# A change to a kernel

A Trainium2 kernel in raw Bass. Each change is traced through the code before it is run; then its result is given, and at the end why.

## The inputs

From the reference program:

~~~python
kernel_name = 'mk_vit_tower_postln_d2_tok_img768_r4_66b065'
~~~

The reference program's inputs, by name, type and shape:

~~~text
x: float32 [32, 3, 84, 84]
L0_tok_conv_w: float32 [192, 3, 16, 16]
L0_tok_conv_b: float32 [192]
L0_tok_pos_table: float32 [1024, 192]
L0_attn_Wq: float32 [192, 48]
L0_attn_Wkv: float32 [192, 384]
L0_attn_Wproj: float32 [192, 192]
L0_attn_bproj: float32 [192]
L0_ffn_Wg: float32 [192, 8]
L0_ffn_W1: float32 [8, 192, 768]
L0_ffn_b1: float32 [8, 768]
L0_ffn_W2: float32 [8, 768, 192]
L0_ffn_b2: float32 [8, 192]
L1_attn_Wq: float32 [192, 384]
L1_attn_Wk: float32 [192, 384]
L1_attn_Wv: float32 [192, 192]
L1_attn_lambda_p: float32 [12, 1, 1]
L1_attn_Wo: float32 [192, 192]
L1_attn_bo: float32 [192]
L1_ffn_Wg: float32 [8, 192]
L1_ffn_bg: float32 [8]
L1_ffn_Wqkv: float32 [576, 192]
L1_ffn_bqkv: float32 [576]
L1_ffn_Wproj: float32 [192, 192]
L1_ffn_bproj: float32 [192]
L1_ffn_A: float32 [8, 16, 192]
L1_ffn_ba: float32 [8, 16]
L1_ffn_Bm: float32 [8, 576, 16]
L1_ffn_bb: float32 [8, 576]
~~~

## The kernel

This version passes the check below. Parts that the changes do not touch are left out, as marked.

~~~python
from contextlib import ExitStack
import concourse.bass as bass
from concourse import mybir
F32 = mybir.dt.float32
F32R = mybir.dt.float32r
I32 = mybir.dt.int32
ALU = mybir.AluOpType
ACT = mybir.ActivationFunctionType
AX = mybir.AxisListType
B, CIN, IMG, PATCH = 32, 3, 84, 16
SIDE = 32
NB = IMG // PATCH
N = NB * NB
T = B * N
C = 192
CA, CB = 128, C - 128
KP = CIN * PATCH * PATCH
KCH = KP // 128
TT = (T + 127) // 128
TP = TT * 128
PAIRS = (TT + 1) // 2
IG = 4
G = B // IG
GT = IG * N
HALF = T // 2
EPS = 1e-5
E, HID = 8, 768
HC = HID // 128
TOPK = 2
PICKS = TOPK * TT
NBLK = (TOPK * T - E) // 128 + E
NDYN = NBLK - E
THR = (T - 1) // 128
WBUF, XBUF, YBUF = 4, 4, 3
TAILR = 80
WCOLS = HID + HC * C
H0, D0 = 8, 24
HG0 = H0 // 2
CH = HG0 * D0
KV = 2 * 128 + C
H1, D1 = 12, 16
HQ = 4
R = 16
ADAPT = 2.0
CONSTS = [("ident", 128), ("mask1", HQ), ("expert_rows", 128), ("iota8", E)]
MOEC = [("tri", 128), ("every", 128), ("iota128", 128), ("thr", THR), ("before", (E + 1) * E * THR), ("over", E),
# ... lines 47 to 52 left out
def rows(t):
    return min(128, T - 128 * t)
def view(ap, dims):
    return bass.AP(tensor=ap.tensor, offset=ap.offset, ap=[list(ap.ap[0])] + [list(d) for d in dims])
def build(nc, io):
    with ExitStack() as ctx:
        def sb(name, shape, dt=F32, scope=ctx):
            return scope.enter_context(nc.sbuf_tensor(name, shape, dt))
        def sem(name):
            return ctx.enter_context(nc.semaphore(name))
        ps = ctx.enter_context(nc.psum_tensor("ps", [128, 8, 512], F32))
# ... lines 64 to 66 left out
        def col(pack, cols, name, r0=0, r1=None):
            at = 0
            for n, width in cols:
                if n == name:
                    return pack[r0:r1 if r1 else pack.shape[0], at:at + width]
                at += width
            raise KeyError(name)
        ident = col(consts, CONSTS, "ident")
        head_mask1 = col(consts, CONSTS, "mask1")
        expert_rows = col(consts, CONSTS, "expert_rows", 0, 104)
        iota8 = col(consts, CONSTS, "iota8")
        moec = sb("moec", [128, sum(w for _, w in MOEC)])
        tri, every, iota128 = (col(moec, MOEC, n) for n in ("tri", "every", "iota128"))
        thresholds, before, over_base = (col(moec, MOEC, n) for n in ("thr", "before", "over"))
        iota_blk, ids, spare_row = (col(moec, MOEC, n) for n in ("iota_blk", "ids", "spare_row"))
        wkv0a, wkv0b = col(w0a, W0A, "wkv0"), col(w0b, W0B, "wkv0")
# ... lines 83 to 89 left out
        wo1a, wo1b = col(w1a, W1A, "wo1"), col(w1b, W1B, "wo1", 0, CB + 1)
        lam_raw = col(w1a, W1A, "lam")
        wg2b = col(w1b, W1B, "wg2", 0, CB + 1)
        wa2a, wa2b = col(w1a, W1A, "wa2"), col(w1b, W1B, "wa2", 0, CB + 1)
        wqkva, wqkvb = col(w1a, W1A, "wqkv"), col(w1b, W1B, "wqkv")
        wbm = col(w1a, W1A, "wbm")
        at_v = sum(w for _, w in W1A[:6]) + 2 * C
        wvg2a = w1a[:, at_v:at_v + C + E]
        wp2a, wp2b = col(w1a, W1A, "wp2"), col(w1b, W1B, "wp2", 0, CB + 1)
        lam_exp = sb("lam_exp", [128, H1])
        lam = sb("lam", [128, 2, 3, HQ])
        neg_half = sb("neg_half", [128, TT])
        x_tok = sb("x_tok", [128, TT, C])
        h_tok = sb("h_tok", [128, TT, C])
        stats = sb("stats", [128, TT, 6])
        mv = sb("mv", [128, TT, 2])
        veps = sb("veps", [128, TT])
        rstd = sb("rstd", [128, TT])
        xa = sb("xa", [CA, TP])
        xb = sb("xb", [CB + 1, TP])
        xpa = sb("xpa", [CA, 32 * B])
        xpb = sb("xpb", [104, 32 * B])
        gate_w = sb("gate_w", [128, 8, G, E])
        gate_s = sb("gate_s", [128, 6, G])
        gates = sb("gates", [128, G, E])
# ... lines 115 to 123 left out
        a0T = sb("a0T", [128, 16, 128], scope=early)
        early.close()
        late = ExitStack()
        v_bd = sb("v_bd", [128, B, 3, 64], scope=late)
        p1 = sb("p1", [128, 2, 3, HQ, 32], scope=late)
        ob = sb("ob", [CB + 1, T], scope=late)
        hwT = sb("hwT", [128, 32 * B], scope=late)
        with ExitStack() as moe:
            sb("below_wqk", [128, 2624], scope=moe)
            wqk_hi = sb("wqk_hi", [128, 4 * C], F32R, scope=moe)
            wqk_lo = sb("wqk_lo", [128, 4 * C], F32R, scope=moe)
            wqk_tail = sb("wqk_tail", [128, 4 * C], F32R, scope=moe)
        s1 = sb("s1", [128, 2, 24, N], scope=late)
        e1 = sb("e1", [128, 2, 24, N], scope=late)
        st1 = sb("st1", [128, 2, 4, 24], scope=late)
        p1T = sb("p1T", [128, 2, 3, 128], scope=late)
        oa = sb("oa", [CA, T], scope=late)
        sb("beside_wqk", [128, 4 * C], scope=late)
        qT = sb("qT", [128, 3, T + 8], scope=late)
        late.close()
        sb("region_one", [128, 16120])
        ffn = ExitStack()
        w1t = sb("w1t", [128, WBUF, WCOLS], scope=ffn)
        w1u = sb("w1u", [TAILR, WBUF, HID], scope=ffn)
        with ExitStack() as first:
            pat = sb("pat", [128, KCH, T + C], scope=first)
            pos_sel = sb("pos_sel", [N + 1, C + T], scope=first)
            posb, sel = pos_sel[:, 0:C], pos_sel[:, C:]
        over_cmp = sb("over_cmp", [128, E * THR], scope=ffn)
# ... lines 153 to 157 left out
        pick_at = sb("pick_at", [128, 2, PICKS], scope=ffn)
        slots = sb("slots", [128, 3, PICKS], I32, scope=ffn)
        in_row = sb("in_row", [128, PICKS, 128], F32R, scope=ffn)
        in_blk = sb("in_blk", [128, PICKS, NBLK], scope=ffn)
# ... lines 162 to 217 left out
        picks_ready, ranks_ready = sem("picks_ready"), sem("ranks_ready")
        onehot_ready, ids_ready = sem("onehot_ready"), sem("ids_ready")
        from_ready, to_ready, expert_ready = sem("from_ready"), sem("to_ready"), sem("expert_ready")
        blk_gate_ready, slot_gate_ready, slot_gate_done = sem("blk_gate_ready"), sem("slot_gate_ready"), sem("slot_gate_done")
        xs_turned, xg_done = sem("xs_turned"), sem("xg_done")
        z_ready, hid_done = sem("z_ready"), sem("hid_done")
        y_ready, ys_done, b2_done = sem("y_ready"), sem("ys_done"), sem("b2_done")
        y2_half = sem("y2_half")
        wqk_cast, wqk_split = sem("wqk_cast"), sem("wqk_split")
        lam_ready = sem("lam_ready")
        v_ready, v_act, v_dve = sem("v_ready"), sem("v_act"), sem("v_dve")
        qk_ready, qk_act, qk_dve = sem("qk_ready"), sem("qk_act"), sem("qk_dve")
        s1_ready, s1_shifted, s1_exp = sem("s1_ready"), sem("s1_shifted"), sem("s1_exp")
        p1_ready, p1T_ready, p1T_done = sem("p1_ready"), sem("p1T_ready"), sem("p1T_done")
        o1_ready, o1_done = sem("o1_ready"), sem("o1_done")
        ce_ready, ha_ready, ha_done, hw_done = sem("ce_ready"), sem("ha_ready"), sem("ha_done"), sem("hw_done")
        def wait(eng, s, value):
            if not isinstance(value, int) or value > 0:
                eng.wait_ge(s, value)
        def tok_bank(first, t):
            return ps[0:rows(t), first + t // 2, (t % 2) * C:(t % 2) * C + C]
        def spread(dst, src, j):
            whole = 512 // N
            cut = 512 - whole * N
            if j == 0:
                return [(view(dst[:, 0:1], [[32, whole], [1, N]]), view(src[:, 0:1], [[N, whole], [1, N]])),
                        (dst[:, 32 * whole:32 * whole + cut], src[:, whole * N:512])]
            rest = N - cut
            return [(dst[:, 32 * whole + cut:32 * whole + N], src[:, 0:rest]),
                    (view(dst[:, 32 * (whole + 1):32 * (whole + 1) + 1], [[32, B - whole - 1], [1, N]]),
                     view(src[:, rest:rest + 1], [[N, B - whole - 1], [1, N]]))]
        def dense(x):
            return x.rearrange("p (b n) -> p b n", n=N)
        def unpadded(x):
            return view(x[:, 0:1], [[32, B], [1, N]])
        QK_ORDER = [("q", 0), ("k", 0), ("q", 1), ("k", 1), ("k", 2), ("q", 2)]
        def adapted(n):
            return view(hwT[:, 512 * n:512 * n + 1], [[32, B // 2], [1, N]])
        def z_bank(j):
            return 2 * (j % 2)
        XT_BANK, Y_BANK = [4, 5], [6, 7]
        B2_AFTER = {1 + p: p for p in range(PAIRS)}
        def y_uses(j):
            return j + sum(b < j for b in B2_AFTER)
        Y_ENDS = {y_uses(j): (ys_done, j + 1) for j in range(NBLK)} | {y_uses(j) + 1: (b2_done, p + 1) for j, p in B2_AFTER.items()}
        def queries_out(quad):
            par, a = quad // 2, quad % 2
            r = slice(32 * quad, 32 * quad + 32)
            return (q0[r, par, a, :, :].rearrange("p (n b) t -> p n b t", n=2),
                    view(ps[r, 4, N * par:N * par + 1], [[512, 2], [2 * N, B // 4], [1, N]]))
        def heads_out(h, r):
            return (s0[32 * h:32 * h + 32, r % 2].rearrange("p (j i) e -> p j i e", i=IG),
                    view(ps[32 * h:32 * h + 32, 0, D0 * h:D0 * h + 1], [[CH, 4], [512, IG], [1, D0]]))
# ... lines 271 to 286 left out
        def _(sp):
            def load(dst, src, s):
                sp.dma_start(dst, src).then_inc(s, 16)
                return 16
            for k in range(KCH):
# ... lines 292 to 297 left out
            def load_block(j, e):
                b = j % WBUF
                if j >= WBUF:
                    sp.wait_ge(y_ready, y_uses(j - WBUF) + 1)
                load(w1t[:, b, :], io["wt"][e], w_in[b])
                load(w1u[:, b, :], io["wu"][e], w_in[b])
# ... lines 304 to 330 left out
        def _(pool):
            count = {}
            def fill(ap, value, s):
                pool.memset(ap, value).then_inc(s, 1)
                count[s] = count.get(s, 0) + 1
                pool.wait_ge(s, count[s])
# ... lines 337 to 346 left out
            def rsqrt(layer):
                for pair in range(PAIRS):
                    ts = slice(2 * pair, min(2 * pair + 2, TT))
                    pool.wait_ge(veps_ready, PAIRS * layer + pair + 1)
                    pool.tensor_tensor(rstd[:, ts], veps[:, ts], neg_half[:, ts], ALU.pow).then_inc(rstd_ready, 1)
                    pool.wait_ge(rstd_ready, PAIRS * layer + pair + 1)
# ... lines 353 to 360 left out
            pool.wait_ge(wqk_cast, 2)
            pool.tensor_tensor(wqk_lo[:, :], wqk1a, wqk_hi[:, :].bitcast(F32), ALU.subtract).then_inc(wqk_split, 1)
            pool.wait_ge(wqk_split, 1)
            pool.tensor_tensor(wqk_tail[CB:128, :], wqk1b, wqk_tail[0:CB, :].bitcast(F32), ALU.subtract).then_inc(wqk_split, 1)
            pool.wait_ge(wqk_split, 2)
            def gather(j):
                b = j % XBUF
                if j >= XBUF:
                    pool.wait_ge(xs_turned, j - XBUF + 1)
                pool.indirect_dma_start(xs[:, b, :], None, io["x_rows"], bass.IndirectOffsetOnAxis(from_row[:, j:j + 1], 0)).then_inc(gathered[b], 16)
            def scatter(j):
                b = j % YBUF
                pool.wait_ge(ys_done, j + 1)
                pool.indirect_dma_start(io["y_rows"], bass.IndirectOffsetOnAxis(to_row[:, j:j + 1], 0), ys[:, b, :], None).then_inc(scattered[b], 16)
# ... lines 375 to 392 left out
        PREP = 10
        PROJ_BANKS = [6, 7, 6, 7]
        def last_group(t):
            return (128 * t + rows(t) - 1) // GT
        @block.tensor
        def _(pe):
            def keep_busy(bank, n, width=128):
                for _ in range(n):
                    pe.matmul(ps[:, bank, 0:width], ident, w1a[:, 0:width] if width > 128 else ident, start=True, stop=True)
            def to_channels(layer, first):
                spare = {0: None, 1: [7] * 4, 2: [3, 3, 3, 0], 3: [4] * 4}[layer]
                for t in range(TT):
                    n = rows(t)
                    at = 128 * (t % 4)
                    if layer and t % 2 == 0:
                        keep_busy(spare[t // 2], 2)
                    if layer:
                        pe.wait_ge(x_ready, (layer - 1) * TT + t + 1)
                    else:
                        pe.wait_ge([x0_dve, x0_act][(t // 2) % 2], t // 4 + 1)
                    pe.transpose(ps[:, first + t // 4, at:at + n], x_tok[0:n, t, 0:CA], ident[0:n, 0:n])
                    pe.transpose(ps[:, first + 2 + t // 4, at:at + n], x_tok[0:n, t, CB:C], ident[0:n, 0:n]).then_inc(xT_ready, 1)
            def padded(x, g):
                return x[:, 128 * g:128 * g + 128]
            def half_of(x, n):
                return view(x[:, 32 * (B // 2) * n:32 * (B // 2) * n + 1], [[32, B // 2], [1, N]])
# ... lines 419 to 424 left out
            for t in range(TT):
                pe.matmul(tok_bank(0, t), sel[:, 128 * t:128 * t + rows(t)], posb,
                          start=False, stop=True, skip_group_check=True).then_inc(conv_done, 1)
            to_channels(0, 4)
            pe.wait_ge(w0_in, 32)
# ... lines 430 to 442 left out
            def turn_a0(r):
                pe.wait_ge(a0_ready, r + 1)
                wait(pe, a0T_done, r - 1)
                for j in range(4):
                    mm = pe.transpose(ps[:, 4 + r % 2, 128 * j:128 * j + 128],
                                      a0[:, r % 2, j // 2, 2 * (j % 2):2 * (j % 2) + 2, :, :], ident)
                mm.then_inc(a0T_ready, 1)
            def keys_by_values(r):
                wait(pe, s0_act, r)
                wait(pe, s0_dve, r)
                for gg in range(2):
                    g = 2 * r + gg
                    for a in range(2):
                        at = CH * (2 * gg + a)
                        for i in range(IG):
                            image = slice(32 * i, 32 * i + N)
                            mm = pe.matmul(ps[:, i, at:at + CH], kv0[image, g, 128 * a:128 * a + 128],
                                           kv0[image, g, 256 + CH * a:256 + CH * a + CH], start=True, stop=True)
                mm.then_inc(s0_ready, 1)
# ... lines 462 to 483 left out
            def project_bias(ts):
                for t in ts:
                    pe.matmul(tok_bank(2, t), xb[CB:CB + 1, 0:rows(t)], bp0, start=(t % 2 == 0), stop=False, skip_group_check=True)
# ... lines 487 to 504 left out
            for t in range(TT):
                if t in (0, 4):
                    pe.wait_ge(xa_done, 3 if t == 0 else 4)
                    pe.wait_ge(xb_done, 3 if t == 0 else 4)
                cols = slice(128 * t, 128 * t + 128)
                pe.matmul(ps[:, 4, E * t:E * t + E], xa[:, cols], wg0a, start=True, stop=False)
                mm = pe.matmul(ps[:, 4, E * t:E * t + E], xb[:, cols], wg0b, start=False, stop=True)
            mm.then_inc(logits_ready, 1)
            def split_product(banks, w_hi, w_lo, w_tail):
                halves = [(ps[:, banks + n, 0:HALF], slice(n * HALF, (n + 1) * HALF)) for n in range(2)]
                for out, tok in halves:
                    pe.matmul(out, w_hi, x_hi[:, tok], start=True, stop=False)
                    pe.matmul(out, w_hi, x_lo[:, tok], start=False, stop=False)
                    pe.matmul(out, w_lo, x_hi[:, tok], start=False, stop=False)
                    pe.matmul(out, w_tail, xt_hi[:, tok], start=False, stop=False)
                for out, tok in halves:
                    mm = pe.matmul(out, w_tail[0:CB + 1], xt_lo[:, tok], start=False, stop=True)
                return mm
            pe.wait_ge(moec_in, 16)
            pe.wait_ge(picks_ready, 1)
            M = lambda t, n: gate_w[0:n, 6, t, :]
# ... lines 526 to 549 left out
            def turn_rows(j):
                pe.wait_ge(gathered[j % XBUF], 16 * (j // XBUF + 1))
                wait(pe, xg_done, 2 * (j - 1))
                bank = XT_BANK[j % 2]
                pe.transpose(ps[:, bank, 0:128], xs[:, j % XBUF, 0:CA], ident)
                pe.transpose(ps[:, bank, 128:256], xs[:, j % XBUF, CB:C], ident).then_inc(xs_turned, 1)
            def block_in(j):
                b = j % WBUF
                pe.wait_ge(xg_done, 2 * (j + 1))
                pe.wait_ge(w_in[b], 32 * (j // WBUF + 1))
                if j == 0:
                    pe.wait_ge(gT_done, 1)
                wait(pe, hid_done, j - 1)
                for k in range(HC):
                    out = ps[:, z_bank(j) + k // 4, 128 * (k % 4):128 * (k % 4) + 128]
                    pe.matmul(out, w1t[:, b, 128 * k:128 * k + 128], xga[:, j % 2, :], start=True, stop=False)
                    mm = pe.matmul(out, w1u[0:CB + 1, b, 128 * k:128 * k + 128], xgb[:, j % 2, :], start=False, stop=True)
                mm.then_inc(z_ready, 1)
            def block_out(j):
                b, use = j % WBUF, y_uses(j)
                pe.wait_ge(hid_done, j + 1)
                if j == 0:
                    pe.wait_ge(to_ready, 1)
                    pe.wait_ge(slot_gate_done, 1)
                if use >= 2:
                    pe.wait_ge(*Y_ENDS[use - 2])
                for k in range(HC):
                    mm = pe.matmul(ps[:, Y_BANK[use % 2], 0:C], hid[:, j % 2, 128 * k:128 * k + 128], w1t[:, b, HID + C * k:HID + C * k + C],
                                   start=(k == 0), stop=(k == HC - 1))
                mm.then_inc(y_ready, 1)
            def bias_out(p, use):
                pe.wait_ge(*Y_ENDS[use - 2])
                for t in range(2 * p, min(2 * p + 2, TT)):
                    mm = pe.matmul(ps[0:rows(t), Y_BANK[use % 2], C * (t % 2):C * (t % 2) + C], gatesT[:, 128 * t:128 * t + rows(t)], b2r,
                                   start=(t % 2 == 0), stop=True, skip_group_check=True)
                mm.then_inc(y_ready, 1)
# ... lines 586 to 596 left out
            def values(gs, terms, start, stop):
                for g in gs:
                    for n, (x, w) in enumerate(terms):
                        mm = pe.matmul(ps[:, 4 + g // 2, 256 * (g % 2):256 * (g % 2) + C], padded(x, g), w,
                                       start=(start and n == 0 and g % 2 == 0), stop=(stop and n == len(terms) - 1), skip_group_check=True)
                return mm
            def query_or_key(n_job, m, terms, start, stop):
                for n in range(2):
                    for j, (w, x) in enumerate(terms):
                        mm = pe.matmul(ps[0:m, 2 * (n_job % 2) + n, 0:HALF], w, half_of(x, n),
                                       start=(start and j == 0), stop=(stop and j == len(terms) - 1))
                return mm
            def attention(call, slots, wa, wb):
                pe.wait_ge(qk_act, QK_JOBS[call])
                pe.wait_ge(qk_dve, QK_JOBS[call])
                pe.wait_ge(v_act, call + 1)
                pe.wait_ge(v_dve, call + 1)
                def scores(g):
                    for bank, slot, row, stack in slots:
                        for i in range(IG):
                            tok = GT * g + N * i
                            keys = k_bd[row:row + 64, stack, :, tok:tok + N]
                            mm = pe.matmul(ps[32 * i:32 * i + 32, 2 * (g % 2) + bank, 4 * N * slot:4 * N * slot + 4 * N],
                                           qT[row:row + 64, stack, tok:tok + 32], keys, start=True, stop=True)
                    mm.then_inc(s1_ready, 1)
                def turn(g):
                    n = G * call + g
                    pe.wait_ge(p1_ready, n + 1)
                    if g >= 1:
                        pe.wait_ge(p1T_done, n)
                    for b in range(3):
                        mm = pe.transpose(ps[:, 4, 128 * b:128 * b + 128], p1[:, g % 2, b, :, :], ident[:, :])
                    mm.then_inc(p1T_ready, 1)
                def times_v(g):
                    n = G * call + g
                    pe.wait_ge(p1T_done, n + 1)
                    if g >= 1:
                        pe.wait_ge(o1_done, n)
                    for b in range(3):
                        for i in range(IG):
                            rr = 64 * (b % 2)
                            col = (128 if b == 2 else 0) + N * i
                            mm = pe.matmul(ps[rr:rr + 64, 5, col:col + N], v_bd[:, IG * g + i, b, :],
                                           p1T[:, g % 2, b, 32 * i:32 * i + N], start=True, stop=True)
                    mm.then_inc(o1_ready, 1)
                def project(t):
                    pe.wait_ge(o1_done, G * call + last_group(t) + 1)
                    if t >= 4 and t % 2 == 0:
                        pe.wait_ge(summed, PAIRS * (2 + call) + t // 2 - 1)
                    cols = slice(128 * t, 128 * t + rows(t))
                    out = ps[0:rows(t), PROJ_BANKS[t // 2], (t % 2) * C:(t % 2) * C + C]
                    pe.matmul(out, oa[:, cols], wa, start=True, stop=False)
                    pe.matmul(out, ob[:, cols], wb, start=False, stop=True).then_inc(proj_ready, 1)
                for step in range(G + 3):
                    if 2 <= step < G + 2:
                        pe.wait_ge(s1_shifted, G * call + step - 1)
                    if 0 < step < G + 2:
                        keep_busy(2 * (step % 2), 2, 384)
                    if step < G:
                        scores(step)
                    if 2 <= step <= G + 1:
                        turn(step - 2)
                    if step >= 3:
                        times_v(step - 3)
                    for t in range(TT):
                        if last_group(t) + 4 == step:
                            project(t)
                for t in range(TT):
                    if last_group(t) + 4 > G + 2:
                        project(t)
            QK_JOBS = [6, 9]
            to_channels(2, 4)
            pe.wait_ge(xa_done, 6)
            pe.wait_ge(xb_done, 6)
            pe.wait_ge(summed, 8)
            pe.wait_ge(wlate_in, 32)
            pe.wait_ge(vbd_zero, 8)
            values(range(G), [(xpa, wv1a), (xpb[0:CB + 1], wv1b)], True, True).then_inc(v_ready, 1)
            pe.wait_ge(wqk_split, 2)
            pe.wait_ge(x_split, 2)
            pe.wait_ge(x_twice, 1)
            for n_job, (kind, stack) in enumerate(QK_ORDER):
                at = (2 * C if kind == "k" else 0) + 128 * stack
                cols = slice(at, at + 128)
                if n_job >= 2:
# ... lines 682 to 689 left out
            def at_group(g, c0, c1):
                return ps[:, 4 + g // 2, 256 * (g % 2) + c0:256 * (g % 2) + c1]
            for g in range(G):
                pe.matmul(at_group(g, 0, C + E), padded(xpa, g), wvg2a, start=(g % 2 == 0), stop=False, skip_group_check=True)
                mm = pe.matmul(at_group(g, C, C + E), padded(xpb[0:CB + 1], g), wg2b, start=False, stop=True, skip_group_check=True)
            mm.then_inc(logits_ready, 1)
            for n in range(2):
# ... lines 697 to 699 left out
            def first_term(n_job):
                c0, m = jobs[n_job]
                query_or_key(n_job, m, [(wqkva[:, c0:c0 + m], xpa)], True, False)
            def second_term(n_job):
                c0, m = jobs[n_job]
                query_or_key(n_job, m, [(wqkvb[:, c0:c0 + m], xpb)], False, False)
            def last_term(n_job):
                c0, m = jobs[n_job]
                query_or_key(n_job, m, [(wbm[:, c0:c0 + m], hwT)], False, True).then_inc(qk_ready, 1)
# ... lines 709 to 733 left out
        def _(act):
            def copy(out, in_):
                return act.activation(out, in_, ACT.Copy)
            def channels_out(layer, first):
                for j in range(2):
                    act.wait_ge(xT_ready, layer * TT + (4 if j == 0 else TT))
                    n = 512 if j == 0 else T - 512
                    outs = spread(xpa, ps[:, first + j, :], j) if layer != 1 else []
                    if layer == 1:
                        outs.append((xa[:, 512 * j:512 * j + n], ps[:, first + j, 0:n]))
                    for out, in_ in outs:
                        ins = copy(out, in_)
                    ins.then_inc(xa_done, 1)
            act.wait_ge(conv_done, 4)
            copy(x_tok[:, 2:4, :], ps[:, 1, 0:2 * C]).then_inc(x0_act, 1)
# ... lines 749 to 756 left out
            for quad in (0, 2):
                ins = copy(*queries_out(quad))
            ins.then_inc(q0_act, 1)
            def a0T_out(r):
                act.wait_ge(a0T_ready, r + 1)
                copy(a0T[:, 4 * r:4 * r + 4, :], ps[:, 4 + r % 2, :]).then_inc(a0T_done, 1)
            for r in range(4):
                act.wait_ge(s0_ready, r + 1)
                for h in (2, 3):
                    ins = copy(*heads_out(h, r))
                ins.then_inc(s0_act, 1)
                if r >= 2:
                    a0T_out(r - 2)
                act.wait_ge(s0_shifted, r + 1)
                act.activation(e0[:, r % 2], s0[:, r % 2], ACT.Exp, scale=D0 ** -0.5).then_inc(s0_exp, 1)
            for half in range(2):
                act.wait_ge(o0_ready, half + 1)
                for out, in_ in reorder(2, half) + reorder(3, half):
                    ins = copy(out, in_)
                ins.then_inc(o0_act, 1)
                if half == 0:
                    a0T_out(2)
                    a0T_out(3)
            channels_out(1, 0)
            def gate_exp(n, tiles):
                act.wait_ge(shift_ready, n + 1)
                act.activation(gate_w[:, 2, 0:tiles], gate_w[:, 1, 0:tiles], ACT.Exp).then_inc(gexp_ready, 1)
            gate_exp(0, TT)
            act.wait_ge(wlate_in, 32)
            copy(wqk_hi[:, :], wqk1a).then_inc(wqk_cast, 1)
            copy(wqk_tail[0:CB, :], wqk1b).then_inc(wqk_cast, 1)
            act.wait_ge(gT_ready, 1)
            copy(gatesT[:, 0:512], ps[0:E, 0, 0:512])
            copy(gatesT[:, 512:T], ps[0:E, 1, 0:T - 512]).then_inc(gT_done, 1)
            for j in range(NBLK):
                act.wait_ge(z_ready, j + 1)
                if j >= 2:
                    act.wait_ge(y_ready, y_uses(j - 2) + 1)
                z = view(ps[:, z_bank(j), 0:1], [[1, HID]])
                act.activation(hid[:, j % 2, :], z, ACT.Relu).then_inc(hid_done, 1)
            act.wait_ge(wlate_in, 32)
            act.activation(lam_exp[:, :], lam_raw[:, :], ACT.Exp).then_inc(lam_ready, 1)
            channels_out(2, 4)
            act.wait_ge(xa_done, 6)
            copy(dense(x_hi[:, :]), unpadded(xpa)).then_inc(x_cast, 1)
            def attention(call, kinds, exps):
                def values_out():
                    act.wait_ge(v_ready, call + 1)
                    for i in (2, 3):
                        for h in range(HQ):
                            src = view(ps[32 * i:32 * i + 32, 4, 16 * h:16 * h + 1], [[256, G], [64, 3], [1, 16]])
                            dst = view(v_bd[32 * h:32 * h + 32, i, 0, 16 * h:16 * h + 1], [[IG * C, G], [64, 3], [1, 16]])
                            mm = copy(dst, src)
                    mm.then_inc(v_act, 1)
                for n_job, (kind, stack, m) in enumerate(kinds):
                    if n_job == call:
                        values_out()
                    act.wait_ge(qk_ready, (6 if call else 0) + n_job + 1)
                    src = ps[0:m, 2 * (n_job % 2) + 1, 0:HALF]
                    if kind == "kq":
                        copy(qT[0:m, stack, HALF:T], ps[m:2 * m, 2 * (n_job % 2) + 1, 0:HALF])
                    if kind == "q":
                        copy(qT[0:m, stack, HALF:T], src).then_inc(qk_act, 1)
                    else:
                        for h in range(HQ):
                            mm = act.activation(k_bd[0:m, stack, h, HALF:T], src, ACT.Copy, scale=head_mask1[0:m, h:h + 1])
                        mm.then_inc(qk_act, 1)
                def p1T_out(g):
                    act.wait_ge(p1T_ready, G * call + g + 1)
                    if g >= 2 or call:
                        act.wait_ge(o1_ready, G * call + g - 1)
                    copy(p1T[:, g % 2, :, :], ps[:, 4, 0:384]).then_inc(p1T_done, 1)
                def o_out(g):
                    act.wait_ge(o1_ready, G * call + g + 1)
                    copy(oa[:, GT * g:GT * g + GT], ps[:, 5, 0:GT])
                    copy(ob[0:CB, GT * g:GT * g + GT], ps[0:CB, 5, 128:128 + GT]).then_inc(o1_done, 1)
                for step in range(G + 3):
                    if step < G:
                        act.wait_ge(s1_shifted, G * call + step + 1)
                        act.activation(e1[:, step % 2, 0:exps], s1[:, step % 2, 0:exps], ACT.Exp, scale=D1 ** -0.5).then_inc(s1_exp, 1)
                    if 2 <= step <= G + 1:
                        p1T_out(step - 2)
                    if step >= 3:
                        o_out(step - 3)
            attention(0, [(x, s, 128) for x, s in QK_ORDER], 24)
            channels_out(3, 0)
            gate_exp(1, G)
            for n in range(2):
                act.wait_ge(ha_ready, n + 1)
                copy(adapted(n), ps[:, 2 + n, 0:HALF].rearrange("p (b n) -> p b n", n=N)).then_inc(ha_done, 1)
            act.wait_ge(gT_ready, 2)
            copy(xpb[96:104, 0:512], ps[0:E, 2, :]).then_inc(gT_done, 1)
            attention(1, [("q", 0, 128), ("k", 0, 128), ("kq", 1, 64)], 12)
        @block.vector
        def _(dve):
            links = [0]
            def link(ins):
                links[0] += 1
                ins.then_inc(dve_chain, 1)
                dve.wait_ge(dve_chain, links[0])
            def over(ap, n):
                return bass.AP(tensor=ap.tensor, offset=ap.offset, ap=[list(d) for d in ap.ap] + [[0, n]])
            dve.wait_ge(conv_done, 2)
            dve.tensor_copy(x_tok[:, 0:2, :], ps[:, 0, 0:2 * C]).then_inc(x0_dve, 1)
            dve.wait_ge(conv_done, 6)
            dve.tensor_copy(x_tok[:, 4:6, :], ps[:, 2, 0:2 * C]).then_inc(x0_dve, 1)
            def channels_out(layer, first):
                for j in range(2):
                    dve.wait_ge(xT_ready, layer * TT + (4 if j == 0 else TT))
                    n = 512 if j == 0 else T - 512
                    outs = spread(xpb[0:CB], ps[CB:128, first + 2 + j, :], j)
                    for out, in_ in outs:
                        ins = dve.tensor_copy(out, in_)
                    ins.then_inc(xb_done, 1)
            dve.wait_ge(pool_set, PREP)
            channels_out(0, 4)
# ... lines 873 to 876 left out
            for quad in (1, 3):
                ins = dve.tensor_copy(*queries_out(quad))
            ins.then_inc(q0_dve, 1)
            def shift0(r):
                dve.wait_ge(s0_ready, r + 1)
                for h in (0, 1):
                    ins = dve.tensor_copy(*heads_out(h, r))
                ins.then_inc(s0_dve, 1)
                dve.wait_ge(s0_dve, r + 1)
                dve.wait_ge(s0_act, r + 1)
                link(dve.tensor_reduce(st0[:, 0, :], s0[:, r % 2], AX.X, ALU.max))
                dve.tensor_tensor(s0[:, r % 2], s0[:, r % 2], over(st0[:, 0, :], D0), ALU.subtract).then_inc(s0_shifted, 1)
            def norm0(r):
                dve.wait_ge(s0_exp, r + 1)
                link(dve.tensor_reduce(st0[:, 1, :], e0[:, r % 2], AX.X, ALU.add))
                link(dve.reciprocal(st0[:, 2, :], st0[:, 1, :]))
                wait(dve, a0T_ready, r - 1)
                for gg in range(2):
                    part = e0[:, r % 2].rearrange("p (g a i) e -> p g i a e", i=IG, g=2)[:, gg]
                    inv = st0[:, 2, :].rearrange("p (g a i) -> p g i a", i=IG, g=2)[:, gg]
                    ins = dve.tensor_tensor(a0[:, r % 2, gg, :, :, 0:D0], part, over(inv, D0), ALU.mult)
                ins.then_inc(a0_ready, 1)
            for r in range(5):
                if r < 4:
# ... lines 901 to 903 left out
            def split_w1(e):
                dve.wait_ge(w1_cast, 2 * (e + 1))
                j = e % 2
                dve.tensor_tensor(w1_lo[:, j, :], w1_raw[:, 0, :], w1_hi[:, j, :].bitcast(F32), ALU.subtract).then_inc(w1_split, 1)
                low = w1_tail[CB:128, j, :]
                dve.tensor_tensor(low, w1_raw[CB:128, 1, :], low.bitcast(F32), ALU.subtract).then_inc(w1_split, 1)
            def split_w2(e):
                dve.wait_ge(w2_cast, 2 * (e + 1))
                j = e % 2
                dve.tensor_tensor(w2_lo[:, j], w2_raw[:, :, 0:CA], w2_hi[:, j].bitcast(F32), ALU.subtract).then_inc(w2_split, 1)
                dve.tensor_tensor(w2_tail[:, j, :, CB:2 * CB], w2_raw[:, :, CA:C], w2_tail[:, j, :, 0:CB].bitcast(F32), ALU.subtract).then_inc(w2_split, 1)
            for half in range(2):
                dve.wait_ge(o0_ready, half + 1)
                for out, in_ in reorder(0, half) + reorder(1, half):
                    ins = dve.tensor_copy(out, in_)
                ins.then_inc(o0_dve, 1)
            def stats_of(layer, pair, first, res):
                t0, t1 = 2 * pair, min(2 * pair + 2, TT)
                n = rows(t0)
# ... lines 923 to 939 left out
            def normalized(layer, pair):
                dve.wait_ge(rstd_ready, PAIRS * layer + pair + 1)
                for t in range(2 * pair, min(2 * pair + 2, TT)):
                    n = rows(t)
                    dve.tensor_scalar(x_tok[0:n, t, :], h_tok[0:n, t, :], mv[0:n, t, 0:1], rstd[0:n, t:t + 1],
                                      ALU.subtract, ALU.mult).then_inc(x_ready, 1)
            def layernorm(layer, banks, res):
                for pair in range(PAIRS):
                    stats_of(layer, pair, banks[pair], res)
                    if pair >= 1:
                        normalized(layer, pair - 1)
                normalized(layer, PAIRS - 1)
            layernorm(0, [2, 3, 4, 5], x_tok)
            halves = [slice(0, 512), slice(512, T)]
            for j, cols in enumerate(halves):
                dve.wait_ge(xT_ready, TT + (4 if j == 0 else TT))
                dve.tensor_copy(xb[0:CB, cols], ps[CB:128, 2 + j, 0:cols.stop - cols.start]).then_inc(xb_done, 1)
            def gating(n, factor, src):
                tiles = src.ap[-2][1] if len(src.ap) == 3 else src.ap[1][1] * src.ap[2][1]
                W = lambda k: gate_w[:, k, 0:tiles, :]
                S = lambda k: gate_s[:, k, 0:tiles]
                grid = view(iota8[:, 0:1], [[0, tiles], [1, E]])
                dve.wait_ge(logits_ready, n + 1)
                dve.tensor_copy(W(0), src).then_inc(logits_read, 1)
                dve.wait_ge(logits_read, n + 1)
                link(dve.tensor_reduce(S(0), W(0), AX.X, ALU.max))
                dve.tensor_tensor(W(1), W(0), over(S(0), E), ALU.subtract).then_inc(shift_ready, 1)
                for pick in range(2):
                    src, top, hot = W(0) if pick == 0 else W(5), S(pick), W(3 + pick)
# ... lines 969 to 1003 left out
            dve.tensor_tensor(blk_ids[:, :, :, :], over(in_blk[:, :, :], 2), view(ids, [[2, PICKS], [0, NBLK], [1, 2]]), ALU.mult)
            dve.tensor_tensor(in_row[:, :, :], over(slots[:, 1, :], 128), view(iota128, [[0, PICKS], [1, 128]]), ALU.is_equal).then_inc(onehot_ready, 1)
            link(dve.tensor_tensor(picked[:, :, :, :], hot, view(gates[:, 0, 0:1], [[0, TOPK], [1, TT * E]]).rearrange("p k (t e) -> p k t e", e=E), ALU.mult))
            link(dve.tensor_reduce(pick_at[:, 1, :].rearrange("p (k t) -> p k t", k=TOPK), picked[:, :, :, :], AX.X, ALU.add))
            dve.tensor_tensor(blk_gate[:, :, :], in_blk[:, :, :], over(pick_at[:, 1, :], NBLK), ALU.mult).then_inc(blk_gate_ready, 1)
            dve.wait_ge(ids_ready, 1)
            found = ps[:, 6, 0:2 * NBLK].rearrange("p (b v) -> p b v", v=2)
# ... lines 1011 to 1020 left out
            def turned(j):
                dve.wait_ge(xs_turned, j + 1)
                wait(dve, z_ready, j - 1)
                bank = XT_BANK[j % 2]
                dve.tensor_copy(xga[:, j % 2, :], ps[:, bank, 0:128]).then_inc(xg_done, 1)
                dve.tensor_copy(xgb[0:CB, j % 2, :], ps[CB:128, bank, 128:256]).then_inc(xg_done, 1)
            turned(0)
            turned(1)
# ... lines 1029 to 1046 left out
            link(dve.tensor_copy(dense(xt_hi[0:CB, :]), unpadded(xpb[0:CB, :])))
            dve.tensor_tensor(dense(xt_lo[0:CB, :]), unpadded(xpb[0:CB, :]), dense(xt_hi[0:CB, :].bitcast(F32)), ALU.subtract).then_inc(x_split, 1)
            dve.wait_ge(x_cast, 1)
            dve.tensor_tensor(dense(x_lo[:, :]), unpadded(xpa), dense(x_hi[:, :].bitcast(F32)), ALU.subtract).then_inc(x_split, 1)
            dve.wait_ge(lam_ready, 1)
            dve.wait_ge(vbd_zero, 8)
            for bank, slot, h in ((0, 1, 0), (1, 1, 4), (1, 2, 8)):
                link(dve.tensor_scalar(lam[:, bank, slot, :], lam_exp[:, h:h + HQ], -1.0, None, ALU.mult))
            def attention(call, kinds, two_sets):
                def values_out():
                    dve.wait_ge(v_ready, call + 1)
                    for i in (0, 1):
                        for h in range(HQ):
                            src = view(ps[32 * i:32 * i + 32, 4, 16 * h:16 * h + 1], [[256, G], [64, 3], [1, 16]])
                            dst = view(v_bd[32 * h:32 * h + 32, i, 0, 16 * h:16 * h + 1], [[IG * C, G], [64, 3], [1, 16]])
                            ins = dve.tensor_copy(dst, src)
                    ins.then_inc(v_dve, 1)
                for n_job, (kind, stack, m) in enumerate(kinds):
                    if n_job == call:
                        values_out()
                    dve.wait_ge(qk_ready, (6 if call else 0) + n_job + 1)
                    src = ps[0:m, 2 * (n_job % 2), 0:HALF]
                    if kind == "kq":
                        dve.tensor_copy(qT[0:m, stack, 0:HALF], ps[m:2 * m, 2 * (n_job % 2), 0:HALF])
                    if kind == "q":
                        dve.tensor_copy(qT[0:m, stack, 0:HALF], src).then_inc(qk_dve, 1)
                    else:
                        dve.tensor_tensor(k_bd[0:m, stack, :, 0:HALF], view(src, [[0, HQ], [1, HALF]]),
                                          over(head_mask1[0:m, :], HALF), ALU.mult).then_inc(qk_dve, 1)
                def shift(g):
                    n = G * call + g
                    dve.wait_ge(s1_ready, n + 1)
                    first = 2 * (g % 2)
                    if two_sets:
                        parts = [(0, 24, view(ps[:, first, 0:1], [[512, 2], [N, 12], [1, N]]))]
                    else:
                        parts = [(0, 8, view(ps[:, first, 0:1], [[N, 8], [1, N]])), (8, 12, view(ps[:, first + 1, 0:1], [[N, 4], [1, N]]))]
                    for a, b, src in parts:
                        top = st1[:, g % 2, 0, a:b]
                        s = s1[:, g % 2, a:b, :]
                        if two_sets:
                            top2 = top.rearrange("p (a b) -> p a b", a=2)
                            s = s.rearrange("p (a b) m -> p a b m", a=2)
                        else:
                            top2 = top
                        link(dve.tensor_reduce(top2, src, AX.X, ALU.max))
                        ins = dve.tensor_tensor(s, src, over(top2, N), ALU.subtract)
                    ins.then_inc(s1_shifted, 1)
                def norm(g):
                    n = G * call + g
                    k = 24 if two_sets else 12
                    dve.wait_ge(s1_exp, n + 1)
                    e = e1[:, g % 2, 0:k, :]
                    total, inv, coef = (st1[:, g % 2, j, 0:k] for j in (1, 2, 3))
                    link(dve.tensor_reduce(total, e, AX.X, ALU.add))
                    link(dve.reciprocal(inv, total))
                    if g >= 2 or call:
                        dve.wait_ge(p1T_ready, n - 1)
                    p = p1[:, g % 2]
                    if two_sets:
                        link(dve.tensor_tensor(coef, inv, lam[:, :, :, :].rearrange("p a b c -> p (a b c)"), ALU.mult))
                        link(dve.tensor_tensor(e, e, over(coef, N), ALU.mult))
                        blk = e.rearrange("p (a b c) m -> p a b c m", a=2, b=3)
                        dve.tensor_tensor(p[:, 0:2, :, 0:N], blk[:, :, 0], blk[:, :, 1], ALU.add)
                        dve.tensor_tensor(p[:, 2, :, 0:N], blk[:, 0, 2], blk[:, 1, 2], ALU.add).then_inc(p1_ready, 1)
                    else:
                        dve.tensor_tensor(view(p[:, 0, 0, 0:1], [[256, 2], [32, HQ], [1, N]]),
                                          e[:, 0:8].rearrange("p (a b) m -> p a b m", a=2),
                                          over(inv[:, 0:8].rearrange("p (a b) -> p a b", a=2), N), ALU.mult)
                        dve.tensor_tensor(p[:, 1, :, 0:N], e[:, 8:12], over(inv[:, 8:12], N), ALU.mult).then_inc(p1_ready, 1)
                for step in range(G + 1):
                    if step < G:
                        shift(step)
                    if step >= 1:
                        norm(step - 1)
            attention(0, [(x, s, 128) for x, s in QK_ORDER], True)
            layernorm(2, PROJ_BANKS, x_tok)
            channels_out(3, 0)
            gating(1, ADAPT, view(ps[:, 4, C:C + 1], [[256, G], [1, E]]))
            dve.wait_ge(gT_ready, 2)
            dve.tensor_copy(xpb[96:104, 512:1024], ps[0:E, 3, :]).then_inc(gT_dve, 1)
            for n in range(2):
                dve.wait_ge(ha_done, n + 1)
                dve.wait_ge(ce_ready, n + 1)
                dve.tensor_tensor(adapted(n), adapted(n), ps[:, 2 + n, 0:HALF].rearrange("p (b n) -> p b n", n=N), ALU.mult).then_inc(hw_done, 1)
            attention(1, [("q", 0, 128), ("k", 0, 128), ("kq", 1, 64)], False)
            layernorm(3, PROJ_BANKS, x_tok)
def kernel(**inputs):
# ... lines 1135 to 1139 left out
    x = a["x"][:, :, :crop, :crop].reshape(B, CIN, NB, PATCH, NB, PATCH)
    tok = np.arange(T)
    row = np.arange(128)
    at = np.arange(NB) * SIDE // NB
    pos = a["L0_tok_pos_table"].reshape(SIDE, SIDE, C)[at][:, at].reshape(N, C)
    def stacked(w):
        w = w.reshape(C, 2, C)
        return np.concatenate([w[:, 0, :128], w[:, 1, :128], w[:, 0, 128:], w[:, 1, 128:]], axis=1)
    def cut(w):
        return np.concatenate([w[..., :CA], w[..., C:C + CA], w[..., C + CA:2 * C], w[..., CA:C], w[..., 2 * C:]], axis=-1)
    def pack(rows, cols, parts):
        out = np.zeros((rows, sum(w for _, w in cols)), np.float32)
        c = 0
        for name, width in cols:
            for r, v in parts[name]:
                out[r:r + v.shape[0], c:c + width] = v
            c += width
        return out
# ... lines 1158 to 1171 left out
    top = {k: [(0, v[:CA])] for k, v in full.items()}
# ... lines 1173 to 1179 left out
    consts = {
# ... lines 1181 to 1183 left out
        "iota8": [(0, np.tile(np.arange(E) - E, (128, 1)))],
# ... lines 1185 to 1211 left out
    for name, v in arrays.items():
        feed[f"in_{name}"] = np.ascontiguousarray(v)
        io[name] = nc.dram_tensor(f"in_{name}", v.shape, F32, kind="ExternalInput").ap()
    io["x_rows"] = nc.dram_tensor("x_rows", (T, C), F32).ap()
    io["y_rows"] = nc.dram_tensor("y_rows", (TOPK * T + 128 * NBLK, C), F32).ap()
    io["out"] = nc.dram_tensor("out", (T, C), F32, kind="ExternalOutput").ap()
# ... lines 1218 to 1221 left out
~~~

## The check

Each version is built for the chip and then run in the instruction-level simulator with its race detector on. The run must end, and the outputs must be finite and agree with the reference within bounds. A version can fail by a data race, a semaphore race, a deadlock, NaN or inf, wrong values, a read of memory that it has not written, or a refusal by the build. The simulator fills memory that was never written with NaN and refuses most reads of bytes that still belong to an earlier tile.

## Change 1, to the kernel above

~~~diff
--- before.py
+++ after.py
@@ -99,6 +99,7 @@
         lam_exp = sb("lam_exp", [128, H1])
         lam = sb("lam", [128, 2, 3, HQ])
         neg_half = sb("neg_half", [128, TT])
+        neg_ident = sb("neg_ident", [128, 128])
         x_tok = sb("x_tok", [128, TT, C])
         h_tok = sb("h_tok", [128, TT, C])
         stats = sb("stats", [128, TT, 6])
@@ -133,7 +134,7 @@
             wqk_hi = sb("wqk_hi", [128, 4 * C], F32R, scope=moe)
             wqk_lo = sb("wqk_lo", [128, 4 * C], F32R, scope=moe)
             wqk_tail = sb("wqk_tail", [128, 4 * C], F32R, scope=moe)
-        s1 = sb("s1", [128, 2, 24, N], scope=late)
+        sb("beside_e1", [128, 2, 24, N], scope=late)
         e1 = sb("e1", [128, 2, 24, N], scope=late)
         st1 = sb("st1", [128, 2, 4, 24], scope=late)
         p1T = sb("p1T", [128, 2, 3, 128], scope=late)
@@ -227,7 +228,8 @@
         lam_ready = sem("lam_ready")
         v_ready, v_act, v_dve = sem("v_ready"), sem("v_act"), sem("v_dve")
         qk_ready, qk_act, qk_dve = sem("qk_ready"), sem("qk_act"), sem("qk_dve")
-        s1_ready, s1_shifted, s1_exp = sem("s1_ready"), sem("s1_shifted"), sem("s1_exp")
+        s1_ready, s1_top, s1_sub, s1_exp = sem("s1_ready"), sem("s1_top"), sem("s1_sub"), sem("s1_exp")
+        neg_done = sem("neg_done")
         p1_ready, p1T_ready, p1T_done = sem("p1_ready"), sem("p1T_ready"), sem("p1T_done")
         o1_ready, o1_done = sem("o1_ready"), sem("o1_done")
         ce_ready, ha_ready, ha_done, hw_done = sem("ce_ready"), sem("ha_ready"), sem("ha_done"), sem("hw_done")
@@ -612,6 +614,8 @@
                 pe.wait_ge(v_act, call + 1)
                 pe.wait_ge(v_dve, call + 1)
                 def scores(g):
+                    if g >= 2 or call:
+                        pe.wait_ge(s1_exp, G * call + g - 1)
                     for bank, slot, row, stack in slots:
                         for i in range(IG):
                             tok = GT * g + N * i
@@ -619,6 +623,14 @@
                             mm = pe.matmul(ps[32 * i:32 * i + 32, 2 * (g % 2) + bank, 4 * N * slot:4 * N * slot + 4 * N],
                                            qT[row:row + 64, stack, tok:tok + 32], keys, start=True, stop=True)
                     mm.then_inc(s1_ready, 1)
+                def subtract(g):
+                    pe.wait_ge(s1_top, G * call + g + 1)
+                    for bank in range(2):
+                        heads = HQ * sum(b == bank for b, *_ in slots)
+                        first = HQ * sum(b < bank for b, *_ in slots)
+                        mm = pe.matmul(ps[:, 2 * (g % 2) + bank, 0:heads * N], neg_ident[:, :], view(st1[:, g % 2, 0, first:first + 1], [[1, heads], [0, N]]),
+                                       start=False, stop=True, skip_group_check=True)
+                    mm.then_inc(s1_sub, 1)
                 def turn(g):
                     n = G * call + g
                     pe.wait_ge(p1_ready, n + 1)
@@ -648,10 +660,8 @@
                     pe.matmul(out, oa[:, cols], wa, start=True, stop=False)
                     pe.matmul(out, ob[:, cols], wb, start=False, stop=True).then_inc(proj_ready, 1)
                 for step in range(G + 3):
-                    if 2 <= step < G + 2:
-                        pe.wait_ge(s1_shifted, G * call + step - 1)
-                    if 0 < step < G + 2:
-                        keep_busy(2 * (step % 2), 2, 384)
+                    if 1 <= step <= G:
+                        subtract(step - 1)
                     if step < G:
                         scores(step)
                     if 2 <= step <= G + 1:
@@ -665,6 +675,7 @@
                     if last_group(t) + 4 > G + 2:
                         project(t)
             QK_JOBS = [6, 9]
+            pe.wait_ge(neg_done, 1)
             to_channels(2, 4)
             pe.wait_ge(xa_done, 6)
             pe.wait_ge(xb_done, 6)
@@ -796,6 +807,7 @@
                 act.activation(hid[:, j % 2, :], z, ACT.Relu).then_inc(hid_done, 1)
             act.wait_ge(wlate_in, 32)
             act.activation(lam_exp[:, :], lam_raw[:, :], ACT.Exp).then_inc(lam_ready, 1)
+            act.activation(neg_ident[:, :], ident, ACT.Copy, scale=-1.0).then_inc(neg_done, 1)
             channels_out(2, 4)
             act.wait_ge(xa_done, 6)
             copy(dense(x_hi[:, :]), unpadded(xpa)).then_inc(x_cast, 1)
@@ -831,13 +843,19 @@
                     copy(oa[:, GT * g:GT * g + GT], ps[:, 5, 0:GT])
                     copy(ob[0:CB, GT * g:GT * g + GT], ps[0:CB, 5, 128:128 + GT]).then_inc(o1_done, 1)
                 for step in range(G + 3):
-                    if step < G:
-                        act.wait_ge(s1_shifted, G * call + step + 1)
-                        act.activation(e1[:, step % 2, 0:exps], s1[:, step % 2, 0:exps], ACT.Exp, scale=D1 ** -0.5).then_inc(s1_exp, 1)
                     if 2 <= step <= G + 1:
                         p1T_out(step - 2)
                     if step >= 3:
                         o_out(step - 3)
+                    if step < G:
+                        act.wait_ge(s1_sub, G * call + step + 1)
+                        first = 2 * (step % 2)
+                        if exps == 24:
+                            act.activation(e1[:, step % 2].rearrange("p (a b) m -> p a b m", a=2), view(ps[:, first, 0:1], [[512, 2], [N, 12], [1, N]]),
+                                           ACT.Exp, scale=D1 ** -0.5).then_inc(s1_exp, 1)
+                        else:
+                            act.activation(e1[:, step % 2, 0:8], view(ps[:, first, 0:1], [[N, 8], [1, N]]), ACT.Exp, scale=D1 ** -0.5)
+                            act.activation(e1[:, step % 2, 8:12], view(ps[:, first + 1, 0:1], [[N, 4], [1, N]]), ACT.Exp, scale=D1 ** -0.5).then_inc(s1_exp, 1)
             attention(0, [(x, s, 128) for x, s in QK_ORDER], 24)
             channels_out(3, 0)
             gate_exp(1, G)
@@ -1073,7 +1091,7 @@
                     else:
                         dve.tensor_tensor(k_bd[0:m, stack, :, 0:HALF], view(src, [[0, HQ], [1, HALF]]),
                                           over(head_mask1[0:m, :], HALF), ALU.mult).then_inc(qk_dve, 1)
-                def shift(g):
+                def top_of(g):
                     n = G * call + g
                     dve.wait_ge(s1_ready, n + 1)
                     first = 2 * (g % 2)
@@ -1083,15 +1101,10 @@
                         parts = [(0, 8, view(ps[:, first, 0:1], [[N, 8], [1, N]])), (8, 12, view(ps[:, first + 1, 0:1], [[N, 4], [1, N]]))]
                     for a, b, src in parts:
                         top = st1[:, g % 2, 0, a:b]
-                        s = s1[:, g % 2, a:b, :]
                         if two_sets:
-                            top2 = top.rearrange("p (a b) -> p a b", a=2)
-                            s = s.rearrange("p (a b) m -> p a b m", a=2)
-                        else:
-                            top2 = top
-                        link(dve.tensor_reduce(top2, src, AX.X, ALU.max))
-                        ins = dve.tensor_tensor(s, src, over(top2, N), ALU.subtract)
-                    ins.then_inc(s1_shifted, 1)
+                            top = top.rearrange("p (a b) -> p a b", a=2)
+                        ins = dve.tensor_reduce(top, src, AX.X, ALU.max)
+                    ins.then_inc(s1_top, 1)
                 def norm(g):
                     n = G * call + g
                     k = 24 if two_sets else 12
@@ -1116,7 +1129,7 @@
                         dve.tensor_tensor(p[:, 1, :, 0:N], e[:, 8:12], over(inv[:, 8:12], N), ALU.mult).then_inc(p1_ready, 1)
                 for step in range(G + 1):
                     if step < G:
-                        shift(step)
+                        top_of(step)
                     if step >= 1:
                         norm(step - 1)
             attention(0, [(x, s, 128) for x, s in QK_ORDER], True)
~~~

### Trace

**Step 1. The diff in order.**
1. `neg_ident`: new [128, 128] F32, 512 bytes per partition.
2. `s1` becomes the unnamed spacer `beside_e1` of the same shape.
3. `s1_shifted` goes; `s1_top`, `s1_sub` and `neg_done` arrive.
4. `scores(g)` gains a wait on `s1_exp`.
5. `subtract(g)`: PE matmul of `neg_ident` by broadcast `st1` row 0 into banks `2*(g%2)+bank`, `start=False`.
6. The step loop drops the `s1_shifted` wait and `keep_busy`; it calls `subtract(step - 1)` first.
7. PE waits `neg_done` before `to_channels(2, 4)`.
8. ACT writes `neg_ident` after `lam_exp`.
9. ACT's exp moves to the end of the step, reads PSUM and waits `s1_sub`.
10. DVE `shift` becomes `top_of`: maxima only, increments `s1_top`.

**Step 2. Layout.** `beside_e1` has the shape of `s1`, so later `late` tensors keep their relative places. The persistent growth is 512 bytes; the full total cannot be formed, since allocations are left out. No remaining printed line names `s1`.

**Step 3. Who writes `neg_ident`?** `act.activation(neg_ident[:, :], ident, ACT.Copy, scale=-1.0).then_inc(neg_done, 1)` runs once. PE waits `neg_done` at 1 after its expert work, and ACT reaches the write after its `hid_done` loop, which needs no later PE work. There is no cycle. The write is ordered before every `subtract`.

**Step 4. Operand legality.** Stationary: [128, 128] F32 in SBUF. Moving: `view(st1[:, g % 2, 0, first:first + 1], [[1, heads], [0, N]])`. In call 0 there are 24 heads over two banks: heads = 12, first = 0 and 12, width 12*25 = 300, under 512. In call 1 the parts are 8 and 4: widths 200 and 100, first 0 and 8. Each output stays in one bank. ACT may read PSUM.

**Step 5. Can one bad partition spread through the identity product?** The product sums over all 128 partitions, so a NaN in any row of `st1` would reach every row. Scores use `qT[row:row + 64, stack, tok:tok + 32]`, so for the last image tok = 775 and the columns run to 806, inside T + 8 = 808. The same read stands in the unchanged code, and a read of unwritten bytes there would already fail the check, so the pad is written by a line left out. All four 32-row quadrants are written with M = 32. No NaN enters this way.

**Step 6. Semaphore and bank order, call 0.**
- g = 0: `scores(0)` fills banks 0 and 1, `s1_ready` = 1. DVE takes both maxima, `s1_top` = 1. PE at step 1 waits 1, subtracts, `s1_sub` = 1. ACT waits 1 and reads banks 0 and 1; `s1_exp` = 1.
- g = 1 uses banks 2 and 3.
- g = 2 returns to banks 0 and 1 and waits `s1_exp` at 1, the exp of g = 0. DVE's read ended before `subtract(0)`.
- g = 7: `scores(7)` waits 6; `subtract(7)` runs at step 8 on `s1_top` = 8.
- Call 1, g = 0 waits 7, and g = 1 waits 8. DVE's `norm(7)` has already waited for `s1_exp` = 8 before the layernorm that feeds `to_channels(3, 0)`, which reuses banks 0 to 3.

No bank conflict appears in this chain.

**Step 7. Reuse of `st1` and `e1`.** `top_of(g + 2)` overwrites row 0 of the same slot. It waits `s1_ready` at g + 3, raised after `subtract(g)` on PE. The Trainium skill's TensorE page says matmuls complete in program order, so the read has ended. `exp(g + 2)` overwrites `e1` after `s1_sub` at g + 3, which follows `s1_top` from a DVE instruction queued behind `norm(g)`. VectorE is strict FIFO. The two reductions in call 1 write disjoint columns 0:8 and 8:12, so the lost `link` between them harms nothing; the increment on the second follows the first.

**Step 8. Does the new step order lock?** At step 3, ACT runs `p1T_out(1)`, `o_out(0)`, then exp(3). `p1T_out(1)` needs `turn(1)`, at PE step 3; that needs `norm(1)`, which needs exp(1) from ACT step 1, and `p1T_done` = 1 from ACT step 2. `o_out(0)` needs `times_v(0)`, also PE step 3, which needs the same `p1T_done`. Exp(3) needs `subtract(3)` at the head of PE step 4, which needs `top_of(3)`, queued on DVE after `norm(1)`. `scores(4)` needs exp(2), ACT step 2. At the end, `project(4)` (last group 6) runs at step 10, after `times_v(7)`; exp(7) was ACT step 7. Everything advances.

**Step 9. Does `subtract` really add onto the scores?** It is issued with `start=False`, so it depends on the written-bits left by `scores`. Those matmuls are `ps[32 * i:32 * i + 32, 2 * (g % 2) + bank, 4 * N * slot:4 * N * slot + 4 * N]` with `start=True, stop=True`. The Trainium skill's PSUM page states that a starting matmul clears the bits of the whole 2 KiB bank over each quadrant it writes, leaving data alone, and that a later non-starting matmul overwrites where the bit is clear.

Take call 0, g = 0, i = 0, bank 0. Its 12 heads are three slots of four: columns 0:100, 100:200 and 200:300. The slot tuple itself is left out, but whatever its order, three starting matmuls hit quadrant 0 of bank 0. The first sets bits on its 100 columns, the second clears those and sets its own, and the third clears again. Only the last slot's 100 columns end set. The data of all three is intact, which is why the DVE maximum is correct.

`subtract(0)` then covers columns 0:300. On the last slot's columns it gives score − max. On the other 200 it finds clear bits and stores −max alone, erasing the scores. Quadrants 1 to 3 and bank 1 behave alike.

**Step 10. Can the previous contents' bits rescue it?** No: the clears happen in every `scores(g)`, after any earlier user of the bank. Group 7 repeats group 0. In call 1, bank 0 holds two slots, so one is lost; bank 1 holds one slot and is right.

**Step 11. What the damage looks like.** In a lost slot all 25 keys of a head get exp(−max/4), the same number. The sum is 25 times it, so normalisation gives 1/25 everywhere: uniform attention. This is finite for ordinary scores. `skip_group_check=True` is set on the call, and the written data is read legally, so no refusal is indicated. Four of six slots in call 0 lose their keys' ranking, and the error enters the residual, the next gating and the output.

**Step 12. Weighing.** Order, reuse and progress close in steps 6 to 8. The cleared bits of step 9 act on every schedule and in every group. The forecast is finite outputs away from the reference. The remaining doubt is whether true softmax is close enough to uniform to stay within bounds.

Verdict before the run: it gives wrong values (chance of passing: 4 in 100).

### Result

The version produced NaN or inf.

~~~text
NonfiniteError: st1 has 10900 nonfinite elements, 42.578125%
~~~

## Trying a fix

Step 9 found the erased slots. In call 1, `over(inv[:, 0:8], N)` spans 128*8*25 = 25600 reads of `st1`; 10900/25 = 436 inverses are nonfinite, likely from the lost slot's 512, where exp(-max/4) underflows to a zero sum. Only each bank's first slot may start.

~~~diff
--- before.py
+++ after.py
@@ -617,10 +617,11 @@
                     if g >= 2 or call:
                         pe.wait_ge(s1_exp, G * call + g - 1)
-                    for bank, slot, row, stack in slots:
+                    for k, (bank, slot, row, stack) in enumerate(slots):
                         for i in range(IG):
                             tok = GT * g + N * i
                             keys = k_bd[row:row + 64, stack, :, tok:tok + N]
                             mm = pe.matmul(ps[32 * i:32 * i + 32, 2 * (g % 2) + bank, 4 * N * slot:4 * N * slot + 4 * N],
-                                           qT[row:row + 64, stack, tok:tok + 32], keys, start=True, stop=True)
+                                           qT[row:row + 64, stack, tok:tok + 32], keys,
+                                           start=all(b != bank for b, *_ in slots[:k]), stop=True, skip_group_check=True)
                     mm.then_inc(s1_ready, 1)
                 def subtract(g):
~~~

The first slot issued in each bank clears every quadrant's bits; later slots overwrite clear, disjoint columns and set their bits. `subtract` then adds -max to every score, so each row has an exponential of 1 and a nonzero sum. The start test follows issue order, so the left-out slot tuples need no guess. No storage or semaphore count changes. What remains is an ordering fault or rounding difference in call 1 that the early stop hid. Chance of passing: 90 in 100.

The patched version passed the check.

The run confirms that starting only the first slot in each bank, once per quadrant, keeps every slot's bits: the check passes. It does not show that underflow made the inverses nonfinite, nor was the patched version run on a chip. The message names no instruction: the `subtract` of bank 0 in call 1 also reads 128*8*25 values of `st1`, so the size alone does not single out `inv`. The patch cures the fault and gives up nothing of the change. The start test follows the order of `slots`, so the left-out tuples matter little. Starting on the first slot by its number would also do if slot 0 comes first in each bank.

## Why change 1 failed

The deciding rule comes from the Trainium skill's PSUM page: a starting matmul clears the written-bits of the whole bank in each quadrant it writes, and a later non-starting matmul overwrites where the bit is clear. Before the change, DVE did the subtraction from PSUM into `s1`. It read only data, which the clears leave alone, so several starting matmuls in one bank did no harm. A chip running change 1 would be harmed: the page reports this clearing as measured on trn2, with no error raised.

The trace in hindsight. Steps 9 and 10 found the mechanism; step 11 went wrong. It said "This is finite for ordinary scores" and that normalisation "gives 1/25 everywhere", assuming without a bound that exp(−max/4) stays representable. A softmax is safe because its largest exponent is 0; a lost slot has no score left to cancel −max. The printed path from `ACT.Exp, scale=D1 ** -0.5` through the sum to `dve.reciprocal(inv, total)` has no floor, so a max of a few hundred can yield 0 and then inf.

Step 12 named only closeness to uniform as a doubt and never weighed NaN or inf against wrong values. The scores' size is not printed, so the code showed the path to inf but not that these inputs take it. Call 0 loses four of six slots, yet its 24-wide reads of `inv` do not match the message's size, so it likely stayed finite.

Step 5 also inferred that the `qT` pad is written by a line left out; the printed lines do not show it.

To carry over. When a matmul with `start=False` is added to finish columns filled by several `start=True` matmuls in one bank, check which written-bits survive. If a softmax's max subtraction is thereby broken, follow exp and reciprocal for overflow and underflow before calling the result finite.
